# A change to a kernel

A Trainium2 kernel in Tile. Each change is traced through the code before it is run; then its result is given, and at the end why.

## The inputs

The reference program's inputs, by name, type and shape:

~~~text
x: float32 [8, 100, 512]
ctx_2048: float32 [8, 361, 512]
itok_BxS_0_1023: int32 [8, 100]
mask_BxS2_ik0: int32 [8, 361]
mask_BxS2_ff1: float32 [8, 361]
L0_xattn_W_kvc: float32 [512, 128]
L0_xattn_W_dq: float32 [512, 192]
L0_xattn_W_uq: float32 [192, 2048]
L0_xattn_W_qr: float32 [192, 1024]
L0_xattn_W_uk: float32 [128, 2048]
L0_xattn_W_kr: float32 [128, 64]
L0_xattn_W_uv: float32 [128, 2048]
L0_xattn_W_o: float32 [2048, 512]
L0_ffn_router_w: float32 [512, 8]
L0_ffn_gate_up_w: float32 [8, 512, 512]
L0_ffn_down_w: float32 [8, 256, 512]
L0_ffn_shared_gate_w: float32 [512, 256]
L0_ffn_shared_up_w: float32 [512, 256]
L0_ffn_shared_down_w: float32 [256, 512]
L1_xattn_Wq: float32 [512, 512]
L1_xattn_bq: float32 [512]
L1_xattn_Wk: float32 [512, 512]
L1_xattn_bk: float32 [512]
L1_xattn_Wv: float32 [512, 512]
L1_xattn_bv: float32 [512]
L1_xattn_Wo: float32 [512, 512]
L1_xattn_bo: float32 [512]
L1_xattn_ln_gamma: float32 [512]
L1_xattn_ln_beta: float32 [512]
L1_xattn_residual_scale: float32 []
L1_ffn_w1: float32 [2048, 512]
L1_ffn_w2: float32 [512, 2048]
L2_xattn_Wq: float32 [512, 512]
L2_xattn_bq: float32 [512]
L2_xattn_Wk: float32 [512, 512]
L2_xattn_bk: float32 [512]
L2_xattn_Wv: float32 [512, 512]
L2_xattn_bv: float32 [512]
L2_xattn_Wo: float32 [512, 512]
L2_xattn_bo: float32 [512]
L2_ffn_w_gate_up: float32 [4096, 512]
L2_ffn_w_down: float32 [512, 2048]
L3_xattn_Wq: float32 [512, 512]
L3_xattn_bq: float32 [512]
L3_xattn_Wk: float32 [512, 512]
L3_xattn_bk: float32 [512]
L3_xattn_Wv: float32 [512, 512]
L3_xattn_bv: float32 [512]
L3_xattn_Wqf: float32 [64, 32]
L3_xattn_Wkf: float32 [64, 32]
L3_xattn_Wo: float32 [512, 512]
L3_xattn_bo: float32 [512]
L3_ffn_topk_idx: int32 [2, 256, 4]
L3_ffn_topk_weight: float32 [2, 256, 4]
L3_ffn_gate_weight: float32 [16, 352, 512]
L3_ffn_up_weight: float32 [16, 352, 512]
L3_ffn_down_weight: float32 [16, 512, 352]
~~~

## The kernel

This version passes the check below. Parts that the changes do not touch are left out, as marked.

~~~python
from contextlib import ExitStack, contextmanager
import concourse.bass as bass
import concourse.tile as tile
from concourse import mybir
from concourse.masks import make_identity
from concourse._compat import with_exitstack
F32 = mybir.dt.float32
BF16 = mybir.dt.bfloat16
I32 = mybir.dt.int32
AF = mybir.ActivationFunctionType
ALU = mybir.AluOpType
AX = mybir.AxisListType
NB, LQ, D, LK = 8, 100, 512, 361
T = NB * LQ
# ... lines 15 to 17 left out
KD = D // 128
NH = 16
KCH = [(0, 128), (128, 128), (256, 105)]
HD = 32
# ... lines 22 to 34 left out
GQ, GW = 25, 128
NG = LQ // GQ
# ... lines 37 to 40 left out
def decoder_kernel(ctx: ExitStack, tc: tile.TileContext, a: dict, out: bass.AP):
# ... lines 42 to 45 left out
    small = ctx.enter_context(tc.tile_pool(name="small", bufs=4))
    dram = ctx.enter_context(tc.tile_pool(name="dram", bufs=1, space=bass.MemoryType.DRAM))
    psum = ctx.enter_context(tc.tile_pool(name="psum", bufs=4, space=bass.MemoryType.PSUM))
# ... lines 49 to 51 left out
        return psum.tile([128, 2, 512], F32, tag="ps2", name="ps2", bufs=2)
    turn = [0]
    def evac(dst, src):
        turn[0] += 1
        if turn[0] % 2:
            nc.vector.tensor_copy(dst, src)
        else:
            nc.scalar.copy(dst, src)
# ... lines 60 to 68 left out
    def matmul(dst, **args):
        ins = nc.tensor.matmul(dst, **args)
        if pinned[0]:
            tc.keep_in_program_order(ins)
    def transpose(dst, src, unit):
        ins = nc.tensor.transpose(dst, src, unit)
        if pinned[0]:
            tc.keep_in_program_order(ins)
    @contextmanager
    def in_order():
        pinned[0] = True
        yield
        pinned[0] = False
    def mm(dst, pairs):
        for i, (lhsT, rhs) in enumerate(pairs):
            matmul(dst, lhsT=lhsT, rhs=rhs, start=(i == 0), stop=(i == len(pairs) - 1))
    def skewed(items, first, second):
        behind = None
        for item in items:
            got = first(item)
            if behind is not None:
                second(*behind)
            behind = (item, got)
        second(*behind)
# ... lines 93 to 131 left out
    def norm_stats(src, nt, rows=128):
# ... lines 133 to 140 left out
        nc.vector.reciprocal(rstd, rstd)
        return mv, rstd
    def normed(dst, src, stats, t):
        mv, rstd = stats
        nc.vector.tensor_scalar(dst, src[:, t, :], mv[:, t, 0:1], rstd[:, t : t + 1], ALU.subtract, ALU.mult)
    def tile_stats(mv, rstd, src, held=False):
# ... lines 147 to 149 left out
        ins = nc.scalar.activation(rstd, mv[:, 1:2], AF.Sqrt, bias=eps[: src.shape[0]])
        if held:
            tc.keep_in_program_order(ins)
        nc.vector.reciprocal(rstd, rstd)
    def transposed(dst, src, rows):
# ... lines 155 to 159 left out
        evac(dst, p[:, : KD * rows].rearrange("p (k q) -> p k q", k=KD))
    def layer_norm_T(pool, yT, nt=NTT, stats=None, held=False):
# ... lines 162 to 165 left out
        for t, rows in TILES[:nt]:
            tile_stats(mv[:, t, :], rstd[:, t : t + 1], x[:, t, :], held and t == 0)
# ... lines 168 to 174 left out
    def out_to_x(oT, pieces, tiles=TILES):
# ... lines 176 to 184 left out
    def compressed_rows(kcT, cx, w):
# ... lines 186 to 188 left out
        nc.scalar.copy(kcT, p[:, :LK])
# ... lines 190 to 197 left out
    def window_attention():
        NWIN = NB * NG
        HQ = 4
        with ExitStack() as st:
            res = st.enter_context(tc.tile_pool(name="l0", bufs=1))
            wk = res.tile([128, NWIN, 2, GW], F32, name="wk")
# ... lines 204 to 217 left out
            with tc.tile_pool(name="l0s", bufs=1) as sp, tc.tile_pool(name="l0c", bufs=2) as cp, in_order():
# ... lines 219 to 230 left out
                def load_cx(b):
                    cxs[b] = cp.tile([128, KD, LK], F32, name="cx", bufs=3)
                    nc.sync.dma_start(out=cxs[b], in_=a["ctxT"][b])
# ... lines 234 to 239 left out
                def compress(b):
                    compressed_rows(both[:, b, 0, :], cxs.pop(b), w)
# ... lines 242 to 323 left out
                def norm_batches(b0):
                    for b in range(b0, b0 + 4):
                        st6 = small.tile([LQ, 6], F32, name="st")
                        tc.keep_in_program_order(nc.vector.bn_stats(st6, xb[:, b, :]))
                        nc.vector.bn_aggr(mvb[:, b, :], st6)
                    four = slice(b0, b0 + 4)
                    nc.scalar.activation(rstdb[:, four], mvb[:, four, 1], AF.Sqrt, bias=eps[:LQ])
                    nc.vector.reciprocal(rstdb[:, four], rstdb[:, four])
# ... lines 332 to 383 left out
                def hidden(b):
# ... lines 385 to 392 left out
                    tc.keep_in_program_order(
# ... lines 394 to 403 left out
                def windows(b):
                    for g in range(NG):
# ... lines 406 to 413 left out
                        tc.keep_in_program_order(
                            nc.sync.dma_start(out=wk[:, i, :, :], in_=both[:, b, :, bass.ds(v, GW)])
# ... lines 416 to 446 left out
                for b in range(NB):
                    p = ps1()
                    for g in range(NG):
                        transpose(p[:, g * KVC : (g + 1) * KVC], wk[:, b * NG + g, 0, :], ident)
# ... lines 451 to 476 left out
            def project(Q, n):
# ... lines 478 to 483 left out
                def part(h):
                    p = ps2()
                    begun.append((h, p))
                    for i, w in enumerate((w_qa, w_qr)):
                        matmul(p[:, i, :HT], lhsT=w[:, 0, h, :], rhs=qcT[:, 0, toks], start=True, stop=False)
                    if h % 2 == 0:
                        return
                    for h, p in begun:
                        for i, w in enumerate((w_qa, w_qr)):
                            rows = slice(i * R, (i + 1) * R)
                            matmul(p[:, i, :HT], lhsT=w[rows, 1, h, :], rhs=qcT[rows, 1, toks], start=False, stop=True)
                    for h, p in begun:
                        by_g = p[:, :, :HT].rearrange("p i (w q) -> p i w q", q=GQ)
                        nc.scalar.copy(qa[:, :, h, :], by_g[:, 0])
                        nc.vector.tensor_tensor(
                            qr[:, :, h, :], by_g[:, 1], ropeq[:, toks].rearrange("p (w q) -> p w q", q=GQ), ALU.mult
                        )
                    begun.clear()
                return qa, qr, [lambda h=h: part(h) for h in range(HQ)]
            def weigh(b, qa, qr):
                s = ps1()
                for g in range(NG):
                    i, j = b * NG + g, b % 4 * NG + g
                    mm(
                        s[:LQ, g * GW : (g + 1) * GW],
                        [(q[:, j, :, :].rearrange("p h q -> p (h q)"), wk[:, i, m, :]) for m, q in enumerate((qa, qr))],
                    )
                sc = hp.tile([LQ, NG, GW], F32, name="sc")
                nc.vector.scalar_tensor_tensor(
                    sc,
                    hide[:, b * NG : (b + 1) * NG, :],
                    NEG,
                    s[:LQ, :].rearrange("p (g k) -> p g k", g=NG),
                    ALU.mult,
                    ALU.add,
                )
                nmx = small.tile([LQ, NG], F32, name="nmx")
                nc.vector.tensor_reduce(nmx, sc, AX.X, ALU.max, negate=True)
                l = small.tile([LQ, NG], F32, name="l")
                for g in range(NG):
                    nc.scalar.activation(
                        sc[:, g, :], sc[:, g, :], AF.Exp, bias=nmx[:, g : g + 1], accum_out=l[:, g : g + 1]
                    )
                nc.vector.reciprocal(l, l)
                nc.vector.tensor_tensor(sc, sc, l.unsqueeze(2).to_broadcast([LQ, NG, GW]), ALU.mult)
                return sc
            def gather(b, sc):
                pt = ps1()
                for g in range(NG):
                    transpose(pt[:, g * LQ : (g + 1) * LQ], sc[:, g, :], ident[:LQ, :LQ])
                pT = hp.tile([GW, NG, LQ], F32, name="pT")
                evac(pT, pt[:, : NG * LQ].rearrange("p (g q) -> p g q", g=NG))
                p = ps1()
                for g in range(NG):
                    mm(p[:, g * LQ : (g + 1) * LQ], [(kcw[:, b * NG + g, :], pT[:, g, :])])
                evac(
                    oc[:, :, b * LQ : (b + 1) * LQ].rearrange("p h (g q) -> p g h q", g=NG),
                    p[:, : NG * LQ].rearrange("p (g h q) -> p g h q", g=NG, h=HQ),
                )
# ... lines 543 to 571 left out
            for part in coming[2]:
                part()
            late = []
            behind = []
            def settle():
                b, sc = behind.pop()
                while late and late[0][1] * 128 < (b + 1) * LQ:
                    outward(*late.pop(0))
                gather(b, sc)
            for u, (Q, n) in enumerate(units):
                qa, qr, _ = coming
                parts = []
                if u + 1 < len(units):
# ... lines 585 to 587 left out
                    parts = coming[2]
                for j in range(4):
                    b = n * 4 + j
                    sc = weigh(b, qa, qr)
                    if parts:
                        parts[j]()
# ... lines 594 to 607 left out
    def latent_attention():
        scale = scale0
        with ExitStack() as st:
# ... lines 611 to 621 left out
            nc.vector.tensor_scalar(qrope, rope[:, :, :LQ], scale, None, ALU.mult)
            qcT = res.tile([96, 2, T], F32, name="qcT")
            with tc.tile_pool(name="l0y", bufs=1) as yp:
# ... lines 625 to 646 left out
            for b in range(NB):
                cx = hp.tile([128, KD, LK], F32, name="cx", bufs=1)
                nc.sync.dma_start(out=cx, in_=a["ctxT"][b])
# ... lines 650 to 664 left out
                nc.scalar.activation(wbias[:, b, :], kid, AF.Abs, bias=seg[:, b : b + 1])
# ... lines 666 to 669 left out
            for g in range(NH // HG):
# ... lines 671 to 677 left out
                for i in range(HG):
                    cols = slice(i * 128, (i + 1) * 128)
                    qn = hp.tile([128, T], F32, name="qn", bufs=1)
                    for n in range(2):
# ... lines 682 to 687 left out
                        nc.scalar.mul(out=qabs[:, i, toks], in_=p[:, :HT], mul=scale)
                qr = qrz[g % 2]
                for n in range(2):
# ... lines 691 to 697 left out
                    for dst, src, j in ((t1, px, 0), (t2, pr, 1)):
                        nc.vector.tensor_tensor(
                            dst.rearrange("p (b q) -> p b q", q=LQ),
# ... lines 701 to 708 left out
                def weigh(b):
                    toks = slice(b * LQ, (b + 1) * LQ)
                    s = ps2()
                    for i in range(HG):
                        mm(
                            s[:LQ, i, :LK],
                            [(qabs[:, i, toks], kcT[:, b, :]), (qr[:, i, toks], krT[:, b, :])],
                        )
                    sc = hp.tile([LQ, HG, LK], F32, name="sc", bufs=1)
                    nc.vector.tensor_tensor(
                        sc, s[:LQ, :, :LK], wbias[:, b : b + 1, :].to_broadcast([LQ, HG, LK]), ALU.add
                    )
                    nmx = small.tile([LQ, HG], F32, name="nmx")
                    nc.vector.tensor_reduce(nmx, sc, AX.X, ALU.max, negate=True)
                    l = small.tile([LQ, HG], F32, name="l")
                    for i in range(HG):
                        nc.scalar.activation(
                            sc[:, i, :], sc[:, i, :], AF.Exp, bias=nmx[:, i : i + 1], accum_out=l[:, i : i + 1]
                        )
                    nc.vector.reciprocal(l, l)
                    for i in range(HG):
                        nc.vector.tensor_scalar(sc[:, i, :], sc[:, i, :], l[:, i : i + 1], None, ALU.mult)
                    return sc
                def gather(b, sc):
                    toks = slice(b * LQ, (b + 1) * LQ)
                    pT = probs_T(hp, sc)
                    p = ps1()
                    mm(
                        p[:, : HG * LQ],
                        [
                            (kc[:kn, b, c, :], pT[:kn, c, :, :].rearrange("p i q -> p (i q)"))
                            for c, (_, kn) in enumerate(KCH)
                        ],
                    )
                    evac(oc[:, :, toks], p[:, : HG * LQ].rearrange("p (i q) -> p i q", i=HG))
                skewed(range(NB), weigh, gather)
# ... lines 745 to 755 left out
    def probs_T(pool, sc):
# ... lines 757 to 760 left out
        pT = pool.tile([128, 3, 2, LQ], F32, name="pT")
        evac(
            pT[:, 0:2, :, :].rearrange("p c i q -> p i c q"),
            p[:, :, : 2 * LQ].rearrange("p i (c q) -> p i c q", c=2),
        )
        kn = KCH[2][1]
        evac(pT[:kn, 2, :, :], p[:kn, :, 2 * LQ : 3 * LQ])
        return pT
    def gated(pool, dst, rows, gate, up, n):
# ... lines 770 to 778 left out
        nc.vector.tensor_tensor(dst, sg[:rows, :n], pu[:rows, :n], ALU.mult)
    def top2_experts(far_rows, aside, follow):
        NP = NSB // 2
        with ExitStack() as st, in_order():
# ... lines 783 to 788 left out
            def norm():
                with tc.tile_pool(name="f0n", bufs=2) as hp:
# ... lines 791 to 849 left out
            before = res.tile([128, E0, E0], F32, name="before")
# ... lines 851 to 895 left out
            slot = res.tile(shape, F32, name="slot")
# ... lines 897 to 904 left out
            for i in range(K0):
                for dst, src in ((where, slot), (weight, prob)):
                    cand = hp.tile(shape, F32, name="cand")
                    nc.vector.tensor_tensor(cand, at[i], src, ALU.mult)
                    nc.vector.tensor_reduce(dst[:, :, i], cand, AX.X, ALU.add)
# ... lines 910 to 915 left out
            for t, rows in TILES:
                for i in range(K0):
                    y = hp.tile([128, D], F32, name="ys", bufs=2 * NTT)
                    if i:
                        nc.scalar.activation(
                            y, x[:, t, :], AF.Identity, bias=shift[:, t, :], scale=weight[:, t, i : i + 1]
# ... lines 922 to 934 left out
                    for other in sends[:-1]:
                        tc.declare_no_dep(sends[-1].ins, other.ins, reason="each token and choice has its own slot")
# ... lines 937 to 981 left out
            def copies(j):
                own = []
                for h, (engine, copy) in enumerate(
                    ((mybir.EngineType.DVE, nc.vector.tensor_copy), (mybir.EngineType.Activation, nc.scalar.copy))
                ):
                    w = wpool.tile([128, 2048], F32, tag="w", name="w")
                    copy(w.rearrange("p (o k n) -> p o k n", o=1, k=KD), gu[:, bass.ds(expert_of(2 * j + h, engine), 1)])
# ... lines 989 to 1013 left out
            def narrow(j, h0T):
                wd = wds.pop(j)
# ... lines 1016 to 1023 left out
                nc.scalar.dma_start(out=back[j * 128 : (j + 1) * 128], in_=o)
            rows = {j: fetch(j) for j in range(3)}
            own = copies(0)
            for j in range(3):
                load_down(j)
            xT = turned(rows.pop(0))
            h = widen(xT, own)
            xT = turned(rows.pop(1))
            h0T = None
            for j in range(NP):
                if j + 1 < NP:
                    own = copies(j + 1)
                if j:
                    narrow(j - 1, h0T)
                    if j + 2 < NP:
                        load_down(j + 2)
                h0T = flip(h)
                if j + 3 < NP:
                    rows[j + 3] = fetch(j + 3)
                if j + 1 < NP:
                    after = turned(rows.pop(j + 2)) if j + 2 < NP else None
                    h = widen(xT, own)
                    xT = after
                next(aside, None)
            for _ in aside:
                pass
            rst.close()
            narrow(NP - 1, h0T)
            out_to_x(hT, downs, TILES[4:])
            hst.close()
            hp = hst.enter_context(tc.tile_pool(name="f0b", bufs=4, reuse_waits="tile"))
            got = {}
            def ask(t):
                rows = TILES[t][1]
                got[t] = hp.tile([128, K0, D], F32, name="got")
                for i in range(K0):
                    nc.gpsimd.indirect_dma_start(
                        out=got[t][:rows, i, :],
                        out_offset=None,
                        in_=back,
                        in_offset=bass.IndirectOffsetOnAxis(ap=where_i[:rows, t, i : i + 1], axis=0),
                    )
            def receive():
                for t, rows in TILES:
                    g = got.pop(t)
                    for i in range(K0):
                        tc.keep_in_program_order(
                            nc.vector.tensor_tensor(x[:rows, t, :], x[:rows, t, :], g[:rows, i, :], ALU.add)
                        )
                    if t + 4 < NTT:
                        ask(t + 4)
                    yield
            for t in range(4):
                ask(t)
            rest = receive()
            follow(rest)
            for _ in rest:
                pass
    def project_q(res, wq, bq, scale=None, behind=None, held=False):
        qT = res.tile([128, KD, T], F32, name="qT")
        with tc.tile_pool(name="qy", bufs=1) as yp:
            yT = yp.tile([128, KD, T], F32, name="yT")
            layer_norm_T(yp, yT, held=held)
            for n in range(2):
                toks = slice(n * HT, (n + 1) * HT)
                for m in range(KD):
                    p = ps1()
                    mm(p[:, :HT], [(wq[:, k, m * 128 : (m + 1) * 128], yT[:, k, toks]) for k in range(KD)])
                    if scale is None:
                        nc.vector.tensor_scalar(qT[:, m, toks], p[:, :HT], bq[:, m : m + 1], None, ALU.add)
                    else:
                        nc.vector.tensor_scalar(qT[:, m, toks], p[:, :HT], bq[:, m : m + 1], scale, ALU.add, ALU.mult)
                    if behind:
                        behind(qT, n, m)
        return qT
    def kv_pieces(pool, ctxT, b, wk, wv, bk, bv, hv=HD, held=False):
        kT = pool.tile([128, KD, LK], F32, name="kT")
        va = pool.tile([128, 3, NH, hv], F32, name="va")
        if hv > HD:
            nc.gpsimd.memset(va[:, :, :, HD:hv], 1.0)
# ... lines 1104 to 1110 stand in the diff
            mm(p[:kn, :], [(ctxT[:, b, k, k0 : k0 + kn], wv[:, k, :]) for k in range(KD)])
            ins = nc.vector.tensor_tensor(
                va[:kn, c, :, 0:HD],
                p[:kn, :].rearrange("p (h d) -> p h d", d=HD),
                bv[:kn, :].rearrange("p (h d) -> p h d", d=HD),
                ALU.add,
            )
            if held:
                tc.keep_in_program_order(ins)
        parts = []
        for i in range(KD):
            parts.append(lambda i=i: keys(i))
            if i < 3:
                parts.append(lambda i=i: values(i))
        return kT, va, parts
    def context_T(p, rows, va, c, pT, j, first, last):
        for g in range(4):
            matmul(
                p[four_heads(g), j * LQ : (j + 1) * LQ],
                lhsT=va[:rows, c, j * 4 + g, 0:HD],
                rhs=pT(g),
                start=first,
                stop=last,
            )
    def weights_of(name):
        wk, wv, wq, wo = (load_w(a[name][i]).rearrange("p (k n) -> p k n", k=KD) for i in (1, 2, 0, 3))
        return wq, wk, wv, wo
    def add_row_to_x(row):
        for t in range(NTT):
            nc.gpsimd.tensor_tensor(x[:, t, :], x[:, t, :], row, ALU.add)
    HR = float(HD) ** 0.5
    LIM = 50.0
    def load_context(st):
        ctxT = st.enter_context(tc.tile_pool(name="ctx", bufs=1, side="right", reuse_waits="tile")).tile(
            [128, NB, KD, LK], F32, name="ctxT"
        )
        loads = [lambda b=b: nc.sync.dma_start(out=ctxT[:, b, :, :], in_=a["ctxT"][b]) for b in range(NB)]
        return ctxT, loads
    def clipped_begin(ctxT, loads, st, between):
        res = st.enter_context(tc.tile_pool(name="a1p", bufs=1, side="right", reuse_waits="tile"))
        bqk = res.tile([128, 2, KD], F32, name="bqk")
        nc.sync.dma_start(out=bqk, in_=a["a1_bqk"])
        rs = res.tile([128, 1], F32, name="rs")
        nc.sync.dma_start(out=rs, in_=a["a1_rs"].partition_broadcast(128))
        mask_i = res.tile([128, NB, 3], I32, name="mask_i")
        nc.sync.dma_start(out=mask_i, in_=a["mask_ik"])
        bv = load_row(res, "a1_bv")
        loads.pop(0)()
        wq, wk, wv, wo = weights_of("a1_w")
        for load in loads:
            load()
        nc.vector.tensor_scalar(rs, rs, 0.0, 0.3, ALU.max, ALU.min)
        msc = res.tile([128, NB, 3], F32, name="msc")
        mbi = res.tile([128, NB, 3], F32, name="mbi")
        nc.vector.tensor_copy(msc, mask_i)
        nc.vector.tensor_scalar(msc, msc, 0.5, None, ALU.is_gt)
        nc.vector.tensor_scalar(mbi, msc, LIM, -LIM, ALU.mult, ALU.add)
        nc.vector.tensor_scalar(msc, msc, 1.0 / HR, None, ALU.mult)
        kst = st.enter_context(ExitStack())
        kvp = kst.enter_context(tc.tile_pool(name="a1k", bufs=2, side="right", reuse_waits="tile"))
        kv = {0: kv_pieces(kvp, ctxT, 0, wk, wv, bqk[:, 1, :], bv, held=True)}
        for i, part in enumerate(kv[0][2]):
            part()
            if i % 2:
                next(between, None)
# ... lines 1176 to 1197 stand in the diff
                    for g in range(4):
                        rows = four_heads(g)
                        matmul(
                            s[g // 2][:kn, g % 2, j * LQ : (j + 1) * LQ],
                            lhsT=kT[rows, j, k0 : k0 + kn],
                            rhs=qT[rows, j, toks],
                            start=True,
                            stop=True,
# ... lines 1206 to 1222 stand in the diff
                    matmul(
                        l[four_heads(g), : KD * LQ],
                        lhsT=ones[:kn, 0:HD],
                        rhs=pTs[c][:kn, g, :],
                        start=c == 0,
                        stop=c == 2,
                    )
            for j in range(KD):
                cols = slice(j * LQ, (j + 1) * LQ)
                for c, (_, kn) in enumerate(KCH):
# ... lines 1233 to 1248 stand in the diff
        kst.close()
        tail()
        with tc.tile_pool(name="a1d", bufs=1) as dp:
            bo, gamma, beta = (load_row(dp, n) for n in ("a1_bo", "a1_gamma", "a1_beta"))
            nc.gpsimd.tensor_scalar(bo, bo, rs, None, ALU.mult)
            add_row_to_x(beta)
            delta = dp.tile([128, NTT, D], F32, name="delta")
            nc.gpsimd.memset(delta[:, NTT - 1, :], 0.0)
            for tiles in (TILES[:4], TILES[4:]):
                for t, rows in tiles:
                    p = ps1()
                    mm(p[:rows, :], [(qT[:, k, t * 128 : t * 128 + rows], wo[:, k, :]) for k in range(KD)])
                    nc.vector.scalar_tensor_tensor(
                        delta[:rows, t, :], p[:rows, :], rs[:rows, :], bo[:rows, :], ALU.mult, ALU.add
                    )
                t0 = tiles[0][0]
                mv, rstd = norm_stats(delta[:, t0 : t0 + len(tiles), :], len(tiles))
                for t, rows in tiles:
                    nc.vector.scalar_tensor_tensor(
                        delta[:rows, t, :],
                        delta[:rows, t, :],
                        mv[:rows, t - t0, 0:1],
                        gamma[:rows, :],
                        ALU.subtract,
                        ALU.mult,
                    )
                    nc.vector.scalar_tensor_tensor(
                        x[:rows, t, :],
                        delta[:rows, t, :],
                        rstd[:rows, t - t0 : t - t0 + 1],
                        x[:rows, t, :],
                        ALU.mult,
                        ALU.add,
                    )
    class Ternary:
        def __init__(self, pool, name):
            self.src = a[name]
            self.name = name
            self.sums = const.tile([128, 4], F32, name=f"sum_{name}")
            self.mean = const.tile([128, 1], F32, name=f"mean_{name}")
            self.inv = const.tile([128, 1], F32, name=f"inv_{name}")
            if pool is not None:
                self.room(pool)
        def room(self, pool):
            self.q = pool.tile([128, 4, 2048], BF16, name=f"q_{self.name}")
        def add_up(self, i, spare):
            tc.keep_in_program_order(
                nc.scalar.activation(spare, load_v(self.src[i]), AF.Abs, accum_out=self.sums[:, i : i + 1])
            )
        def average(self):
            s1 = small.tile([128, 1], F32, name="wsum1")
            nc.vector.tensor_reduce(s1, self.sums, AX.X, ALU.add)
            p = ps1()
            mm(p[:, 0:1], [(ones, s1)])
            nc.vector.tensor_scalar(self.mean, p[:, 0:1], 1.0 / (INTER * D), EPS, ALU.mult, ALU.max)
            nc.vector.reciprocal(self.inv, self.mean)
        def quantise(self, i):
            w = load_v(self.src[i])
            nc.vector.tensor_scalar(w, w, self.inv, 1.0, ALU.mult, ALU.min)
            nc.vector.tensor_scalar(w, w, -1.0, MAGIC, ALU.max, ALU.add)
            nc.scalar.activation(self.q[:, i, :], w, AF.Identity, bias=unmagic)
    unmagic = const.tile([128, 1], F32, name="unmagic")
    nc.vector.memset(unmagic, -MAGIC)
    def first_block(ctxT, begun):
        with ExitStack() as st:
            w1 = Ternary(st.enter_context(tc.tile_pool(name="f1q", bufs=1)), "f1_w1")
            w2 = Ternary(None, "f1_w2")
            fillers = [lambda w=w, i=i: w.add_up(i, w1.q[:, i, :]) for w in (w1, w2) for i in range(4)]
            fillers += [w1.average, w2.average] + [lambda i=i: w1.quantise(i) for i in range(4)]
            def tail():
                w2.room(st.enter_context(tc.tile_pool(name="f1r", bufs=1)))
                for i in range(4):
                    w2.quantise(i)
            clipped_attention(ctxT, begun, st, fillers, tail)
            quantised_ffn(w1, w2)
    def quantised_ffn(w1, w2):
        NI = INTER // 128
        q1, q2 = w1.q, w2.q.rearrange("p i (k n) -> p (i k) n", n=D)
        with tc.tile_pool(name="f1h", bufs=2) as hp:
            def quantise(dst, src, rows):
                dst, src = dst[:rows, :], src[:rows, :]
# ... lines 1330 to 1333 left out
                nc.vector.reciprocal(s, amax)
                nc.vector.tensor_scalar(s, s, 127.0, None, ALU.mult)
                nc.vector.tensor_scalar(src, src, s, MAGIC, ALU.mult, ALU.add)
                nc.scalar.activation(dst, src, AF.Identity, bias=unmagic[:rows, :])
                step = small.tile([128, 1], F32, name="step")[:rows, :]
                nc.vector.reciprocal(step, s)
                return step
            def transposed_b(dst, src, nk, rows):
                for k0 in range(0, nk, 8):
# ... lines 1343 to 1350 left out
                    evac(dst[:, k0 : k0 + n, :], p[:, : n * rows].rearrange("p (k q) -> p k q", k=n))
# ... lines 1352 to 1359 left out
            def widen(t, rows, got):
# ... lines 1361 to 1364 left out
                for n in range(4):
                    p = ps1()
                    mm(p[:rows, :], [(yqT[:, k, :rows], q1[:, k, n * 512 : (n + 1) * 512]) for k in range(KD)])
                    nc.scalar.activation(h[:rows, n * 512 : (n + 1) * 512], p[:rows, :], AF.Relu, scale=step[:rows, :])
# ... lines 1369 to 1380 left out
            for i in range(NTT + 2):
                if i < NTT:
                    started[i] = start(i)
                if 0 <= i - 1 < NTT:
                    wide[i - 1] = widen(*TILES[i - 1], started.pop(i - 1))
                if 0 <= i - 2:
                    narrow(*TILES[i - 2], wide.pop(i - 2))
    def softmax_attention(ctxT):
        with ExitStack() as st:
            res = st.enter_context(tc.tile_pool(name="a2", bufs=1))
            wq, wk, wv, wo = weights_of("a2_w")
            bqk = res.tile([128, 2, KD], F32, name="bqk")
            nc.sync.dma_start(out=bqk, in_=a["a2_bqk"])
            bv, bo = load_row(res, "a2_bv"), load_row(res, "a2_bo")
            kvp = st.enter_context(tc.tile_pool(name="a2k", bufs=2))
            kv = {0: kv_pieces(kvp, ctxT, 0, wk, wv, bqk[:, 1, :], bv)}
            for part in kv[0][2]:
                part()
            qT = project_q(res, wq, bqk[:, 0, :], scale=1.0 / float(HD) ** 0.5)
# ... lines 1400 to 1402 left out
            weights, found = {}, {}
            def score(u):
                b, j = units[u]
                kT = kv[b][0]
                s = [ps2(), ps2()]
                for g in range(4):
                    rows = four_heads(g)
                    matmul(
                        s[g // 2][:LQ, g % 2, :LK],
                        lhsT=qT[rows, j, b * LQ : (b + 1) * LQ],
                        rhs=kT[rows, j, :],
# ... lines 1414 to 1418 left out
                for i in range(2):
                    nmx = small.tile([LQ, 2], F32, name="nmx")
                    nc.vector.tensor_reduce(nmx, s[i][:LQ, :, :LK], AX.X, ALU.max, negate=True)
                    for g in range(2):
                        h = i * 2 + g
                        nc.scalar.activation(
                            sc[:, h, :], s[i][:LQ, g, :LK], AF.Exp, bias=nmx[:, g : g + 1], accum_out=l[:, h : h + 1]
                        )
                nc.vector.reciprocal(l, l)
                for h in range(4):
                    nc.vector.tensor_scalar(sc[:, h, :], sc[:, h, :], l[:, h : h + 1], None, ALU.mult)
                weights[u] = sc
            def fill(u):
                b, j = units[u]
                if b + 1 < NB:
                    if j == 0:
                        kv[b + 1] = kv_pieces(kvp, ctxT, b + 1, wk, wv, bqk[:, 1, :], bv)
                    k, v = kv[b + 1][2][0::2], kv[b + 1][2][1::2]
                    for part in ([k[0], k[1]], [k[2], v[0]], [k[3], v[1]], [v[2]])[j]:
                        part()
            def turn_over(u):
                sc = weights.pop(u)
                pT = hp.tile([128, 3, 4, LQ], F32, name="pT")
                for c, (k0, kn) in enumerate(KCH):
# ... lines 1443 to 1445 left out
                    evac(pT[:kn, c, :, :].rearrange("p g q -> p (g q)"), pt[:kn, : 4 * LQ])
                return pT
            def gather(u, pT):
                b, j = units[u]
                if j == 0:
                    found[b] = ps1()
                p, va = found[b], kv[b][1]
                for c, (_, kn) in enumerate(KCH):
                    context_T(p, kn, va, c, lambda g: pT[:kn, c, g, :], j, c == 0, c == 2)
                if j == KD - 1:
                    evac(
                        qT[:, :, b * LQ : (b + 1) * LQ], p[:, : KD * LQ].rearrange("p (j q) -> p j q", j=KD)
                    )
                    del found[b], kv[b]
            with in_order():
# ... lines 1461 to 1463 left out
                for u in range(len(units)):
                    pT = turn_over(u)
                    if u + 2 < len(units):
                        score(u + 2)
                    gather(u, pT)
                    if 2 <= u + 1 < len(units):
                        fill(u + 1)
            out_to_x(qT, [wo[:, k, :] for k in range(KD)])
    def divided(dst, p, eps=None):
        o = p[:LQ, : 8 * HV].rearrange("p (h d) -> p h d", d=HV)
        rl = small.tile([LQ, 8], F32, name="rl")
        if eps is None:
            nc.vector.reciprocal(rl, o[:, :, HD])
        else:
            nc.vector.tensor_scalar(rl, o[:, :, HD], eps, None, ALU.add)
            nc.vector.reciprocal(rl, rl)
        nc.vector.tensor_tensor(
            dst.rearrange("p (h d) -> p h d", d=HD),
            o[:, :, 0:HD],
            rl.unsqueeze(2).to_broadcast([LQ, 8, HD]),
# ... lines 1484 to 1508 left out
    def linear_attention(ctxT, first_done):
        F = 64
        JP = KD // 2
        halves = [slice(i * F, (i + 1) * F) for i in range(2)]
        with ExitStack() as st, in_order():
            res = st.enter_context(tc.tile_pool(name="a3", bufs=1))
            wq, wk, wv, wo = weights_of("a3_w")
            bqk = res.tile([128, 2, KD], F32, name="bqk")
            nc.sync.dma_start(out=bqk, in_=a["a3_bqk"])
            bv, bo = load_row(res, "a3_bv"), load_row(res, "a3_bo")
# ... lines 1519 to 1522 left out
            kvp = st.enter_context(tc.tile_pool(name="a3k", bufs=2))
            def of_head(m, g):
                return feat[four_heads(g), m, g * F : (g + 1) * F]
            kv = {0: kv_pieces(kvp, ctxT, 0, wk, wv, bqk[:, 1, :], bv)}
            for part in kv[0][2][0::2]:
                part()
            qp = res.tile([128, JP, 4, T], F32, name="qp")
            due = []
            def query_features(qT, n, jp):
                toks = slice(n * HT, (n + 1) * HT)
                p = [ps2(), ps2()]
                for g in range(4):
                    for i, part in enumerate(halves):
                        matmul(
                            p[g // 2][part, g % 2, :HT],
                            lhsT=of_head(0, g),
                            rhs=qT[four_heads(g), 2 * jp + i, toks],
# ... lines 1540 to 1544 left out
            def behind(qT, n, m):
                if due:
                    due.pop()()
                if m % 2:
                    due.append(lambda: query_features(qT, n, m // 2))
            qT = project_q(res, wq, bqk[:, 0, :], behind=behind)
# ... lines 1551 to 1554 left out
            def features(b, c):
# ... lines 1556 to 1559 left out
                for j in range(KD):
                    for g in range(4):
                        matmul(
                            s[g // 2][:kn, g % 2, j * F : (j + 1) * F],
                            lhsT=kv[b][0][four_heads(g), j, k0 : k0 + kn],
# ... lines 1565 to 1577 left out
            def sums(b):
                kp, va = kps.pop(b), kv.pop(b)[1]
# ... lines 1580 to 1601 left out
                nc.scalar.copy(sT.rearrange("p i n -> p (i n)"), p)
                return sT
            def turned(sT):
# ... lines 1605 to 1608 left out
                nc.scalar.copy(z.rearrange("p i j n -> p (i j n)"), p)
                return z
            def attend(b, z):
                toks = slice(b * LQ, (b + 1) * LQ)
                p = ps2()
                for m in range(2):
                    for jp in range(JP):
                        for i, part in enumerate(halves):
                            for g in range(4):
                                c0 = (m * JP + jp) * LQ
                                matmul(
                                    p[four_heads(g), i, c0 : c0 + LQ],
                                    lhsT=z[part, m, jp, four_heads(g)],
                                    rhs=qp[part, jp, g, toks],
# ... lines 1623 to 1625 left out
                rl = hp.tile([128, 2, JP * LQ], F32, name="rl")
                nc.vector.tensor_scalar(rl, p[:, :, JP * LQ : 2 * JP * LQ], 1e-8, None, ALU.add)
                nc.vector.reciprocal(rl, rl)
                for i in range(2):
                    nc.vector.tensor_tensor(
                        qT[:, i::2, toks],
                        p[:, i, : JP * LQ].rearrange("p (j q) -> p j q", j=JP),
                        rl[:, i, :].rearrange("p (j q) -> p j q", j=JP),
# ... lines 1634 to 1642 left out
            def out_part(i):
                p = ps1()
                mm(p, [(qT[:, k, NT3 * 128 : NT3 * 128 + 128], w) for k, w in enumerate(woks)])
# ... lines 1646 to 1648 left out
            for b in range(NB + 1):
                if 0 < b < NB:
                    kv[b] = kv_pieces(kvp, ctxT, b, wk, wv, bqk[:, 1, :], bv)
                keys, values = (kv[b][2][0::2], kv[b][2][1::2]) if b < NB else ([], [])
                if b == 0:
                    keys = []
                    values[1:] = [lambda v=values[1:3]: (v[0](), due.pop()(), v[1]())]
                for part in keys[:2]:
                    part()
                if b:
                    sT = sums(b - 1)
                if b == NB - 1:
                    out_to_x(qT, woks, TILES[:NT3])
# ... lines 1662 to 1665 left out
                for part in keys[2:]:
                    part()
                if b:
                    z = turned(sT)
                for c in range(3):
                    if b < NB:
                        features(b, c)
                    for part in values[c : c + 1]:
                        part()
                if b:
                    attend(b - 1, z)
            out_to_x(qT, woks, TILES[NT3 + 1 :])
# ... lines 1678 to 1695 left out
    def route():
        slots = table[: E3 * SLOTS, :].rearrange("(e h p) w -> p e h w", e=E3, h=2)
        shape = [128, NT3, E3]
        with tc.tile_pool(name="rt", bufs=1) as rp:
# ... lines 1700 to 1710 left out
            tc.keep_in_program_order(nc.vector.tensor_copy(idx, idx_i))
# ... lines 1712 to 1723 left out
            for k, hit in enumerate(hits):
                tc.keep_in_program_order(
                    nc.vector.tensor_tensor(hit, eid, idx[:, :, k : k + 1].to_broadcast(shape), ALU.is_equal)
                )
                dst = tmp if k else coef
                nc.vector.tensor_tensor(dst, hit, w_k[:, :, k : k + 1].to_broadcast(shape), ALU.mult)
# ... lines 1730 to 1759 left out
            at = rp.tile(shape, F32, name="at")
            nc.vector.scalar_tensor_tensor(at, eid, float(SLOTS), place, ALU.mult, ALU.add)
            own = rp.tile([128, NT3], F32, name="own")
            tc.keep_in_program_order(nc.vector.tensor_scalar(own, tid, float(E3 * SLOTS), None, ALU.add))
# ... lines 1764 to 1769 left out
            for k, hit in enumerate(hits):
# ... lines 1771 to 1774 left out
                tc.keep_in_program_order(nc.vector.tensor_copy(said[:, :, k, 0], tid))
# ... lines 1776 to 1778 left out
            for k in range(K3):
                for t in range(NT3):
# ... lines 1781 to 1791 left out
                    for t2, other in told[:-1]:
                        if t2 == t:
                            tc.add_manual_dep(
                                told[-1][1].ins,
                                other.ins.name,
                                mybir.DependencyInfo(mybir.DependencyClass.Sync, mybir.DependencyReason.DATA),
                            )
                        else:
                            tc.declare_no_dep(told[-1][1].ins, other.ins, reason="a row is of one token")
    def read_slots(pool):
        slots = table[: E3 * SLOTS, :].rearrange("(e h p) w -> p e h w", e=E3, h=2)
        read = pool.tile([SH, E3, 2, 2], F32, name="read")
        nc.gpsimd.dma_start(out=read, in_=slots)
        tc.keep_in_program_order(nc.vector.tensor_copy(r_row, read[:, :, :, 0]))
# ... lines 1806 to 1811 left out
    def scatter(dst, at, src):
        writes.append(
            nc.gpsimd.indirect_dma_start(
                out=dst, out_offset=bass.IndirectOffsetOnAxis(ap=at, axis=0), in_=src, in_offset=None
            )
        )
        for other in writes[:-1]:
            tc.declare_no_dep(writes[-1].ins, other.ins, reason="each token has its own row")
    def spread_normal():
        tiles = [(t, min(128, T3P - t * 128)) for t in range(NT3 + 1)]
        with tc.tile_pool(name="f3y", bufs=2) as yp:
# ... lines 1823 to 1829 left out
    def routed_experts():
        with ExitStack() as st:
# ... lines 1832 to 1868 left out
            def narrow(e, hT):
# ... lines 1870 to 1897 left out
                tc.declare_no_dep(adds[1].ins, adds[0].ins, reason="an expert's slots have different rows")
            skewed(range(E3), widen, narrow)
        with tc.If(nc.values_load(n_over, min_val=0, max_val=E3 * T3) > 0), ExitStack() as st:
# ... lines 1901 to 1946 left out
    with ExitStack() as later:
        begun = []
        def follow(between):
            ctxT, loads = load_context(later)
            begun.extend((ctxT, clipped_begin(ctxT, loads, first, between)))
# ... lines 1952 to 1954 left out
        ctxT = begun[0]
        softmax_attention(ctxT)
        gated_ffn()
        linear_attention(ctxT, spread_normal)
    routed_experts()
def _layouts(i):
# ... lines 1961 to 1972 left out
    o["ctxT"] = i["ctx_2048"].transpose(0, 2, 1).reshape(NB, KD, 128, LK).transpose(0, 2, 1, 3)
# ... lines 1974 to 2048 left out
def kernel(**inputs):
# ... lines 2050 to 2055 left out
    for name, v in _layouts(inputs).items():
        arrays[f"in_{name}"] = v
        args[name] = nc.dram_tensor(f"in_{name}", v.shape, _mybir.dt.from_np(v.dtype), kind="ExternalInput").ap()
# ... lines 2059 to 2063 left out
~~~

## The check

Each version is built for the chip and then run in the instruction-level simulator with its race detector on. The run must end, and the outputs must be finite and agree with the reference within bounds. A version can fail by a data race, a semaphore race, a deadlock, NaN or inf, wrong values, a read of memory that it has not written, or a refusal by the build. The simulator fills memory that was never written with NaN and refuses most reads of bytes that still belong to an earlier tile. Tile gives a tile its slot at its first write; tiles of one tag take their slots in the order in which the code first writes them, while other ready work may be reordered; a deadlock over slots is found when the kernel is built. The race detector takes semaphore waits and drains, with what follows from them, as order. Queue order serves between TensorE's matmuls and transposes, except in the row-tile case below; on another engine it does not order a compute instruction's write after an earlier compute instruction's read, whatever the distance. It also counts as data races, when nothing orders them, two engines on one PSUM bank and 32-partition quadrant, reads included; two matmuls from different row tiles of one tiling mode into one bank and quadrant; and two Pool instructions in which different Q7 cores both read or both write the same 16 partitions, the cores being counted from each operand's start partition. A wait on an engine's compute instruction covers its earlier compute instructions. Most reads of SBUF or PSUM bytes last written under another tensor's name are refused, padding included.

## Change 1, to the kernel above

~~~diff
--- before.py
+++ after.py
@@ -1104,7 +1104,9 @@
         def keys(m):
             p = ps1()
             mm(p[:, :LK], [(wk[:, k, m * 128 : (m + 1) * 128], ctxT[:, b, k, :]) for k in range(KD)])
-            nc.scalar.activation(kT[:, m, :], p[:, :LK], AF.Identity, bias=bk[:, m : m + 1])
+            ins = nc.scalar.activation(kT[:, m, :], p[:, :LK], AF.Identity, bias=bk[:, m : m + 1])
+            if held:
+                tc.keep_in_program_order(ins)
         def values(c):
             k0, kn = KCH[c]
             p = ps1()
@@ -1176,22 +1178,23 @@
                 next(between, None)
         return wq, wk, wv, wo, bqk, bv, rs, msc, mbi, kst, kvp, kv
     def clipped_attention(ctxT, begun, st, fillers, tail):
-        root = HR
+        root, held = HR, tc.keep_in_program_order
         wq, wk, wv, wo, bqk, bv, rs, msc, mbi, kst, kvp, kv = begun
         res = st.enter_context(tc.tile_pool(name="a1", bufs=1))
         qT = project_q(res, wq, bqk[:, 0, :], held=True)
         hst = st.enter_context(ExitStack())
         hp = hst.enter_context(tc.tile_pool(name="a1h", bufs=2))
+        weights = {}
         def weigh(b):
             toks = slice(b * LQ, (b + 1) * LQ)
             kT, _, _ = kv[b]
             parts = []
             if b + 1 < NB:
-                kv[b + 1] = kv_pieces(kvp, ctxT, b + 1, wk, wv, bqk[:, 1, :], bv)
+                kv[b + 1] = kv_pieces(kvp, ctxT, b + 1, wk, wv, bqk[:, 1, :], bv, held=True)
                 parts = list(kv[b + 1][2])
-            pTs = []
+            pTs = weights[b] = []
             for c, (k0, kn) in enumerate(KCH):
-                pT = hp.tile([128, 4, KD * LQ], F32, name="pT", bufs=6)
+                pT = hp.tile([128, 4, KD * LQ], F32, name="pT", bufs=5)
                 pTs.append(pT)
                 s = [ps2(), ps2()]
                 for j in range(KD):
@@ -1206,17 +1209,30 @@
                         )
                 for i in range(2):
                     dst = pT[:kn, 2 * i : 2 * i + 2, :]
-                    nc.vector.tensor_scalar(dst, s[i][:kn, :, : KD * LQ], LIM * root, -LIM * root, ALU.min, ALU.max)
-                    nc.scalar.activation(
-                        dst, dst, AF.Exp, bias=mbi[:kn, b, c : c + 1], scale=msc[:kn, b, c : c + 1]
-                    )
-                for part in parts[c * 3 : (c + 1) * 3]:
-                    part()
+                    held(
+                        nc.vector.tensor_scalar(
+                            dst, s[i][:kn, :, : KD * LQ], LIM * root, -LIM * root, ALU.min, ALU.max
+                        )
+                    )
+                    held(
+                        nc.scalar.activation(
+                            dst, dst, AF.Exp, bias=mbi[:kn, b, c : c + 1], scale=msc[:kn, b, c : c + 1]
+                        )
+                    )
+                if c == 0 and b:
+                    for part in parts[0:3:2]:
+                        part()
+                    gather(b - 1)
+                    for part in parts[1:2]:
+                        part()
+                else:
+                    for part in parts[c * 3 : (c + 1) * 3]:
+                        part()
                 if c < 2 and fillers:
                     fillers.pop(0)()
-            return pTs
-        def gather(b, pTs):
+        def gather(b):
             _, va, _ = kv.pop(b)
+            pTs = weights.pop(b)
             p, l = ps1(), ps1()
             for c, (_, kn) in enumerate(KCH):
                 for g in range(4):
@@ -1233,16 +1249,21 @@
                     context_T(p, kn, va, c, lambda g: pTs[c][:kn, g, cols], j, c == 0, c == 2)
             l, p = l[:, : KD * LQ], p[:, : KD * LQ]
             rl = hp.tile([128, KD * LQ], F32, name="rl")
-            nc.scalar.copy(rl, l)
-            nc.vector.scalar_tensor_tensor(rl, rl, 1e-8, rl, ALU.mult, ALU.add)
-            nc.vector.reciprocal(rl, rl)
-            nc.vector.tensor_tensor(
-                qT[:, :, b * LQ : (b + 1) * LQ],
-                p.rearrange("p (j q) -> p j q", j=KD),
-                rl.rearrange("p (j q) -> p j q", j=KD),
-                ALU.mult,
-            )
-        skewed(range(NB), weigh, gather)
+            held(nc.scalar.copy(rl, l))
+            held(nc.vector.scalar_tensor_tensor(rl, rl, 1e-8, rl, ALU.mult, ALU.add))
+            held(nc.vector.reciprocal(rl, rl))
+            held(
+                nc.vector.tensor_tensor(
+                    qT[:, :, b * LQ : (b + 1) * LQ],
+                    p.rearrange("p (j q) -> p j q", j=KD),
+                    rl.rearrange("p (j q) -> p j q", j=KD),
+                    ALU.mult,
+                )
+            )
+        with in_order():
+            for b in range(NB):
+                weigh(b)
+            gather(NB - 1)
         while fillers:
             fillers.pop(0)()
         hst.close()
~~~

### Trace

1. Hunks in diff order.
 - `keys(m)`: the ACT Identity that writes `kT[:, m, :]` is kept in program order when `held`. This also covers batch 0 in `clipped_begin`, which passes `held=True`.
 - `root, held = HR, tc.keep_in_program_order`: a new local name. `weights = {}` is added.
 - `weigh`: `kv_pieces` gets `held=True`; `pTs = weights[b] = []`; tag `pT` goes from 6 bufs to 5.
 - Clamp (DVE) and Exp (ACT) are held. For `b > 0` at `c == 0`, parts 0 and 2 run, then `gather(b - 1)`, then part 1.
 - `gather(b)`: pops `weights`; its one ACT and three DVE instructions are held.
 - The driver becomes `with in_order(): for b ... weigh(b)`, then `gather(NB - 1)`. Matmuls there are now pinned.

2. Names. `held` in `clipped_attention` is a function, while `project_q(..., held=True)` and `kv_pieces(..., held=True)` use it only as a keyword, so their own parameter receives True. `gather` is defined after `weigh` but both exist before the loop calls them. `weights[b]` is filled by `weigh(b)` and popped once by `gather(b)`. `kv.pop(b - 1)` occurs in `weigh(b)` after `kv[b]` was read; `kv[b]` was created in `weigh(b - 1)`, or in `clipped_begin` for b=0. No key is missing.

3. Parts list. The order from `kv_pieces` is k0, v0, k1, v1, k2, v2, k3 (seven).
 - b=0: c=0 runs k0, v0, k1; c=1 runs v1, k2, v2; c=2 runs k3.
 - b=1..6: c=0 runs `parts[0:3:2]` = k0, k1, then gather, then `parts[1:2]` = v0. The rest is as above.
 - b=7: `parts` is empty and the slices are empty; `gather(6)` still runs.
 Every key chunk and every value chunk is written once before `weigh(b + 1)` or `gather(b + 1)` reads it.

4. Does tag `va` (2 slots) deadlock? va0 and va1 take both slots. va2 is first written by v0 in `weigh(1)`. Its slot is va0's, last read by `context_T` in `gather(0)`. In the code `gather(0)` stands before `part()` for `parts[1:2]`. On PE, the gather matmuls precede v0's matmuls because `pinned[0]` is set. On DVE, v0's add is held behind the gather's multiply. A middle trip, b=4: va5 needs va3, freed by `gather(3)`, again just before v0. The moved k0 and k1 touch only `kT`.

5. Tag `kT` (2 slots). kT(b+1) is first written in `weigh(b)` at c=0 and needs kT(b-1). Its readers are the score matmuls of `weigh(b - 1)`, all earlier in program order. `gather` discards kT (`_, va, _`), so k0 ahead of the gather waits on nothing later.

6. Tag `pT` with 5 slots. Number the tiles 3b + c; tile n needs tile n-5 released.
 - Tiles 0, 1, 2 (b=0) and 3 (b=1, c=0) take four slots. `gather(0)` then frees 0, 1, 2. Tile 4 takes the fifth, tile 5 reuses 0.
 - Middle, b=4: tile 12 needs 7 = (2,1), freed by `gather(2)` in `weigh(3)`. Tile 14 needs 9 = (3,0), freed by `gather(3)`, which is before c=1.
 - Last: tile 23 needs 18 = (6,0), freed by `gather(6)` in `weigh(7)` at c=0. The peak is four live tiles at a gather, so five slots suffice, and the pool shrinks by 6400 bytes per partition.

7. PSUM slots. `ps2` has `bufs=2` of two banks each. Each c takes both; the clamp of each i reads `s[i]` and releases it. The clamps of c=0 precede the next score matmuls. `gather` takes two `ps1` tiles, and each key or value part takes one. The `ps1` body is not printed; the psum pool has 4 bufs, and four single-bank slots plus 4 banks of ps2 make the 8 banks. With k0 and k1 possibly still being evacuated, `l` and `p` fit in the other two, and the evacuations of k0 and k1 are held ahead of the gather's copy. `l` is written first though named second; slots are given at first write, so this is harmless.

8. Can the pinned queues form a cycle? ACT holds: clamp-dependent Exp, then k0 and k1 Identity, then the gather copy, then the filler's `add_up`. DVE holds: clamps, then the three gather instructions, then v0. PE holds: scores, k0, k1, gather, v0. Take b=1, c=0: Exp needs the clamp; the clamp needs the scores; k0's Identity needs k0's matmul; the gather matmuls need Exp(0, 0..2), all earlier on ACT; the copy needs `l`; DVE needs `rl`. Each edge points backward in code order. `average` in a filler puts a pinned `mm` behind an unpinned reduce of `sums`, which needs only earlier held `add_up` calls. That goes backward too. `load_v` slots are in lines left out; the order in which fillers are called is unchanged.

9. Does the newly held Identity in `clipped_begin` trap something? It interleaves with `next(between, None)`, whose held adds need gathers into `got`; `ask(t + 4)` follows the adds of t. Keys depend on `ctxT`, `wk` and PE only, all loaded by earlier code. The following held Sqrt of `project_q` comes later.

10. PSUM hazards. Scores: row group g writes bank `s[g // 2][.., g % 2]`, one row tile per bank within a tile; reuse waits for the DVE read, which itself followed the matmuls. Gather: `l` has one group per quadrant. `p` runs j outside and c inside, so a start at j+1 clears the bits of groups already finished. The Trainium skill's PSUM page says such a clear touches bits, not data, so the finished columns survive. ACT reads `l` and DVE reads `p`, which are different banks.

11. `qT` overwrite: `gather(b - 1)` writes columns of batch b-1. `weigh(b)` reads batch b and later ones read higher columns. All readers of the b-1 columns were issued in `weigh(b - 1)`, and the DVE write depends, through `rl` and `p`, on gather matmuls behind them on PE, which completes matmuls in order. The values match the earlier formula; no arithmetic changed.

12. Operands: every held instruction keeps its old operands, so legality is unaltered. `in_order()` clears `pinned` on exit, so the tail is unpinned as before, assuming no outer pinned context; the call of `first_block` is not printed, and an outer one would only lose pinning after this point.

13. Weighing: the riskiest new access is the first write of va(b+1) into va(b-1)'s slot. It is closed by `gather(b - 1)` standing before `for part in parts[1:2]` with both engines pinned. Next is `pT` at five slots, closed by the count in step 6. The forecast is a pass; the residual risk lies in how held ACT work meets the unprinted filler loads.

Verdict before the run: it passes the check (chance of passing: 87 in 100).

### Result

The version passed the check. It also gave the right result on a Trainium2 chip.

## Why change 1 passed

A near version deadlocked:

~~~text
DeadlockException: Deadlock detected!
Tile w_9465 (needed by I-9466, InstDMACopy from kernel.py::62) is waiting for a slot of tag 'w' (without tag= or offset=, a tile's tag is its name) of pool 'w' (bufs=4); all of that tag's slots are held by w_6892, w_6894, w_6898, w_9463.
Tile va_7282 (needed by I-7317, InstTensorTensor from kernel.py::1114) is waiting for a slot of tag 'va' (without tag= or offset=, a tile's tag is its name) of pool 'a1k' (bufs=2); all of that tag's slots are held by va_6918, va_7163.
[cut]
~~~

From that version to this one:

~~~diff
--- before.py
+++ after.py
@@ -1185,4 +1185,5 @@
         hst = st.enter_context(ExitStack())
         hp = hst.enter_context(tc.tile_pool(name="a1h", bufs=2))
+        weights = {}
         def weigh(b):
             toks = slice(b * LQ, (b + 1) * LQ)
@@ -1192,7 +1193,7 @@
                 kv[b + 1] = kv_pieces(kvp, ctxT, b + 1, wk, wv, bqk[:, 1, :], bv, held=True)
                 parts = list(kv[b + 1][2])
-            pTs = []
+            pTs = weights[b] = []
             for c, (k0, kn) in enumerate(KCH):
-                pT = hp.tile([128, 4, KD * LQ], F32, name="pT", bufs=6)
+                pT = hp.tile([128, 4, KD * LQ], F32, name="pT", bufs=5)
                 pTs.append(pT)
                 s = [ps2(), ps2()]
@@ -1219,11 +1220,18 @@
                         )
                     )
-                for part in parts[c * 3 : (c + 1) * 3]:
-                    part()
+                if c == 0 and b:
+                    for part in parts[0:3:2]:
+                        part()
+                    gather(b - 1)
+                    for part in parts[1:2]:
+                        part()
+                else:
+                    for part in parts[c * 3 : (c + 1) * 3]:
+                        part()
                 if c < 2 and fillers:
                     fillers.pop(0)()
-            return pTs
-        def gather(b, pTs):
+        def gather(b):
             _, va, _ = kv.pop(b)
+            pTs = weights.pop(b)
             p, l = ps1(), ps1()
             for c, (_, kn) in enumerate(KCH):
@@ -1254,5 +1262,7 @@
             )
         with in_order():
-            skewed(range(NB), weigh, gather)
+            for b in range(NB):
+                weigh(b)
+            gather(NB - 1)
         while fillers:
             fillers.pop(0)()
~~~

The likeliest break was the tag `va`, with two slots in pool `a1k`. In `weigh(1)`, v0 makes the first write of va(2) while va(0) and va(1) hold both slots. va(0) is released only after the matmuls of `gather(0)`. Here `gather(b - 1)` stands before `for part in parts[1:2]`, so in the pinned PE order and the held DVE order everything that frees va(0) precedes the v0 add.

The near version ran all parts inside `weigh`, with `skewed(range(NB), weigh, gather)` calling `gather(0)` after the whole of `weigh(1)`. The held v0 add waited for va(0). The later clamps were held behind that add on DVE, the later scores needed those clamps to free `ps2`, and the gather matmuls were pinned behind those scores. The message shows this: a `va` tile needed by an InstTensorTensor, both slots held by `va_6918, va_7163`. That these are batches 0 and 1 is likely, not printed. The waiting tile of tag `w` is likely a consequence.

In the passing kernel before the change the same skewed order stood, but these adds were not held (`held=False`) and the loop opened no `in_order()`, so the gather could go ahead. The deciding rule is first-write slot allocation, with the fixed orders in the code, and the message confirms it.

The trace in hindsight. The forecast was right. Step 4 decided it: v0's first write of va(b+1) comes after `gather(b - 1)` on both PE and DVE. Recounted, step 6 holds: tile 12 needs 7, tile 14 needs 9, tile 23 needs 18, four tiles live at a gather, 6400 bytes saved.

Step 9 is false in "Keys depend on `ctxT`, `wk` and PE only": the Identity also takes `bias=bk[:, m : m + 1]`, a `kT` slot and a `ps1()` tile. Nothing printed makes these a trap.

Step 7 rested on the unprinted `ps1` body, step 8 on unprinted `load_v`, step 12 on the unprinted call of `first_block`. The pass settles that no slot cycle arises through these in this build.

To carry over. When instructions of a software-pipelined loop are newly held in program order, check for each tag that the last reader of the slot being reused stands before the new tile's first write in that order; a skewed loop that worked unheld can deadlock.
